# Zero-filling of the expert row buffers in DRAM before the token scatter

A Trainium2 kernel in Tile, reviewed for correctness before it was run.

## The reference

~~~python
import numpy as np
import jax
import jax.numpy as jnp
def _softmax(x, axis=-1):
    return jax.nn.softmax(x, axis=axis)
def _gelu(x):
    return jax.nn.gelu(x, approximate=True)
def _silu(x):
    return jax.nn.silu(x)
def _sigmoid(x):
    return jax.nn.sigmoid(x)
def _layernorm(x, axis=-1, eps=1e-05):
    m = jnp.mean(x, axis=axis, keepdims=True)
    v = jnp.var(x, axis=axis, keepdims=True)
    return (x - m) / jnp.sqrt(v + eps)
def _scatter_add(tgt, idx, src, axis=0):
    return tgt.at[idx].add(src)
def _segment_sum(src, seg, n):
    return jax.ops.segment_sum(src, seg, n)
kernel_name = 'mk_seq_preln_d1_jaxref_r4_e22d92'
def setup_inputs(seed: int=0):
    np.random.seed(seed)
    _w = jnp.asarray
    def _L0_attn_setup():
        import jax, jax.numpy as jnp
        import numpy as np
        NUM_HEADS = 16
        EMBED_DIM = 256
        def _linear_attention(x, Wq, bq, Wk, bk, Wv, bv, Wo, bo):
            B, S, D = x.shape
            H = NUM_HEADS
            hd = D // H
            v = (x @ Wv + bv).reshape(B, S, H, hd)
            q = (x @ Wq + bq).reshape(B, S, H, hd)
            k = (x @ Wk + bk).reshape(B, S, H, hd)
            q = jax.nn.elu(q) + 1.0
            k = jax.nn.elu(k) + 1.0
            qT = q.transpose(1, 0, 2, 3)
            kT = k.transpose(1, 0, 2, 3)
            vT = v.transpose(1, 0, 2, 3)
            s0 = jnp.zeros((B, H, hd, hd), dtype=x.dtype)
            z0 = jnp.zeros((B, H, hd), dtype=x.dtype)
            def step(carry, qkv):
                s, z = carry
                q_i, k_i, v_i = qkv
                s = s + jnp.einsum('bhd,bhm->bhdm', k_i, v_i)
                z = z + k_i
                qs = jnp.einsum('bhd,bhdm->bhm', q_i, s)
                qz = jnp.einsum('bhd,bhd->bh', q_i, z)[..., None]
                return ((s, z), qs / (qz + 1e-06))
            (_, _), values = jax.lax.scan(step, (s0, z0), (qT, kT, vT))
            values = values.transpose(1, 0, 2, 3).reshape(B, S, D)
            return values @ Wo + bo
        key = jax.random.key(seed)
        ks = jax.random.split(key, 6)
        B, S, D = (4, 512, EMBED_DIM)
        sc = 1.0 / np.sqrt(D)
        return {'x': jax.random.normal(ks[0], (B, S, D), dtype=jnp.float32), 'mask': jnp.ones((B, S), dtype=jnp.int32), 'Wq': jax.random.normal(ks[1], (D, D), dtype=jnp.float32) * sc, 'bq': jnp.zeros((D,), dtype=jnp.float32), 'Wk': jax.random.normal(ks[2], (D, D), dtype=jnp.float32) * sc, 'bk': jnp.zeros((D,), dtype=jnp.float32), 'Wv': jax.random.normal(ks[3], (D, D), dtype=jnp.float32) * sc, 'bv': jnp.zeros((D,), dtype=jnp.float32), 'Wo': jax.random.normal(ks[4], (D, D), dtype=jnp.float32) * sc, 'bo': jnp.zeros((D,), dtype=jnp.float32)}
    _L0_attn_in = _L0_attn_setup()
    def _L0_ffn_setup():
        import jax, jax.numpy as jnp
        import numpy as np
        S, B, H, F, E, K = (512, 2, 256, 512, 8, 2)
        def _moe_forward(hidden_states, router_w, w1, b1, w2, b2):
            s, b, h = hidden_states.shape
            T = s * b
            x = hidden_states.reshape(T, h)
            logits = jnp.einsum('th,eh->te', x, router_w)
            topk_logits, topk_idx = jax.lax.top_k(logits, K)
            probs = jax.nn.softmax(topk_logits, axis=-1)
            combine = jnp.zeros((T, E), dtype=x.dtype)
            combine = combine.at[jnp.arange(T)[:, None], topk_idx].add(probs.astype(x.dtype))
            hmid = jnp.einsum('th,efh->etf', x, w1) + b1[:, None, :]
            hmid = jax.nn.gelu(hmid, approximate=False)
            y = jnp.einsum('etf,ehf->eth', hmid, w2) + b2[:, None, :]
            out = jnp.einsum('eth,te->th', y, combine)
            return out.reshape(s, b, h)
        key = jax.random.key(seed)
        ks = jax.random.split(key, 6)
        std = 0.02
        return {'hidden_states': jax.random.normal(ks[0], (S, B, H), dtype=jnp.float32), 'router_w': jax.random.normal(ks[1], (E, H), dtype=jnp.float32) * std, 'w1': jax.random.normal(ks[2], (E, F, H), dtype=jnp.float32) * (1.0 / np.sqrt(H)), 'b1': jnp.zeros((E, F), dtype=jnp.float32), 'w2': jax.random.normal(ks[3], (E, H, F), dtype=jnp.float32) * (1.0 / np.sqrt(F)), 'b2': jnp.zeros((E, H), dtype=jnp.float32)}
    _L0_ffn_in = _L0_ffn_setup()
    _d = {'L0_attn_x': _L0_attn_in['x'], 'L0_attn_mask': _L0_attn_in['mask'], 'L0_attn_Wq': _L0_attn_in['Wq'], 'L0_attn_bq': _L0_attn_in['bq'], 'L0_attn_Wk': _L0_attn_in['Wk'], 'L0_attn_bk': _L0_attn_in['bk'], 'L0_attn_Wv': _L0_attn_in['Wv'], 'L0_attn_bv': _L0_attn_in['bv'], 'L0_attn_Wo': _L0_attn_in['Wo'], 'L0_attn_bo': _L0_attn_in['bo'], 'L0_ffn_router_w': _L0_ffn_in['router_w'], 'L0_ffn_w1': _L0_ffn_in['w1'], 'L0_ffn_b1': _L0_ffn_in['b1'], 'L0_ffn_w2': _L0_ffn_in['w2'], 'L0_ffn_b2': _L0_ffn_in['b2']}
    _x0 = _d['L0_attn_x']
    _d['L0_attn_x'] = jax.random.normal(jax.random.fold_in(jax.random.key(seed), 1), (4, 2048, 256), dtype=_x0.dtype)
    del _x0
    return _d
def reference(L0_attn_x, L0_attn_mask, L0_attn_Wq, L0_attn_bq, L0_attn_Wk, L0_attn_bk, L0_attn_Wv, L0_attn_bv, L0_attn_Wo, L0_attn_bo, L0_ffn_router_w, L0_ffn_w1, L0_ffn_b1, L0_ffn_w2, L0_ffn_b2):
    def _L0_attn_ref(x, mask, Wq, bq, Wk, bk, Wv, bv, Wo, bo):
        import jax, jax.numpy as jnp
        import numpy as np
        NUM_HEADS = 16
        EMBED_DIM = 256
        def _linear_attention(x, Wq, bq, Wk, bk, Wv, bv, Wo, bo):
            B, S, D = x.shape
            H = NUM_HEADS
            hd = D // H
            v = (x @ Wv + bv).reshape(B, S, H, hd)
            q = (x @ Wq + bq).reshape(B, S, H, hd)
            k = (x @ Wk + bk).reshape(B, S, H, hd)
            q = jax.nn.elu(q) + 1.0
            k = jax.nn.elu(k) + 1.0
            qT = q.transpose(1, 0, 2, 3)
            kT = k.transpose(1, 0, 2, 3)
            vT = v.transpose(1, 0, 2, 3)
            s0 = jnp.zeros((B, H, hd, hd), dtype=x.dtype)
            z0 = jnp.zeros((B, H, hd), dtype=x.dtype)
            def step(carry, qkv):
                s, z = carry
                q_i, k_i, v_i = qkv
                s = s + jnp.einsum('bhd,bhm->bhdm', k_i, v_i)
                z = z + k_i
                qs = jnp.einsum('bhd,bhdm->bhm', q_i, s)
                qz = jnp.einsum('bhd,bhd->bh', q_i, z)[..., None]
                return ((s, z), qs / (qz + 1e-06))
            (_, _), values = jax.lax.scan(step, (s0, z0), (qT, kT, vT))
            values = values.transpose(1, 0, 2, 3).reshape(B, S, D)
            return values @ Wo + bo
        return _linear_attention(x, Wq, bq, Wk, bk, Wv, bv, Wo, bo)
    def _L0_ffn_ref(hidden_states, router_w, w1, b1, w2, b2):
        import jax, jax.numpy as jnp
        import numpy as np
        S, B, H, F, E, K = (512, 2, 256, 512, 8, 2)
        def _moe_forward(hidden_states, router_w, w1, b1, w2, b2):
            s, b, h = hidden_states.shape
            T = s * b
            x = hidden_states.reshape(T, h)
            logits = jnp.einsum('th,eh->te', x, router_w)
            topk_logits, topk_idx = jax.lax.top_k(logits, K)
            probs = jax.nn.softmax(topk_logits, axis=-1)
            combine = jnp.zeros((T, E), dtype=x.dtype)
            combine = combine.at[jnp.arange(T)[:, None], topk_idx].add(probs.astype(x.dtype))
            hmid = jnp.einsum('th,efh->etf', x, w1) + b1[:, None, :]
            hmid = jax.nn.gelu(hmid, approximate=False)
            y = jnp.einsum('etf,ehf->eth', hmid, w2) + b2[:, None, :]
            out = jnp.einsum('eth,te->th', y, combine)
            return out.reshape(s, b, h)
        return _moe_forward(hidden_states, router_w, w1, b1, w2, b2)
    x = L0_attn_x
    x = x + _L0_attn_ref(_layernorm(x, axis=-1), L0_attn_mask, L0_attn_Wq, L0_attn_bq, L0_attn_Wk, L0_attn_bk, L0_attn_Wv, L0_attn_bv, L0_attn_Wo, L0_attn_bo)
    x = x + _L0_ffn_ref(_layernorm(x, axis=-1), L0_ffn_router_w, L0_ffn_w1, L0_ffn_b1, L0_ffn_w2, L0_ffn_b2)
    return x
_drawn_inputs = setup_inputs
def setup_inputs(seed=0):
    import zlib
    import numpy as np
    out = dict(_drawn_inputs(seed))
    spreads = {'L0_attn_bq': (0.0, 1.462),
     'L0_attn_bk': (0.0, 2.0),
     'L0_attn_bv': (0.0, 0.1),
     'L0_attn_bo': (0.0, 0.1),
     'L0_ffn_b1': (0.0, 0.1),
     'L0_ffn_b2': (0.0, 0.1)}
    factors = {}
    for name, (base, spread) in spreads.items():
        noise = np.random.default_rng([zlib.crc32(name.encode()), seed]).standard_normal(out[name].shape)
        drawn = base * np.exp(spread * noise) if base else spread * noise
        out[name] = jnp.asarray(drawn.astype(out[name].dtype))
    for name, factor in factors.items():
        out[name] = (out[name] * factor).astype(out[name].dtype)
    return out
~~~

## The kernel before

This version passed the check below.

~~~python
from contextlib import ExitStack
import concourse.bass as bass
import concourse.tile as tile
from concourse import mybir
from concourse.bass import ds, ts
from concourse.masks import make_identity, make_upper_triangular
from concourse._compat import with_exitstack
F32 = mybir.dt.float32
I32 = mybir.dt.int32
U32 = mybir.dt.uint32
AF = mybir.ActivationFunctionType
ALU = mybir.AluOpType
AX = mybir.AxisListType
P = 128
HEADS = 16
HD = 16
VW = HD + 1
LN_EPS = 1e-5
DEN_EPS = 1e-6
@with_exitstack
def kernel_body(
    ctx: ExitStack,
    tc: tile.TileContext,
    x: bass.AP,
    wq: bass.AP,
    wk: bass.AP,
    wv: bass.AP,
    wo: bass.AP,
    bq: bass.AP,
    bk: bass.AP,
    bv: bass.AP,
    bo: bass.AP,
    rw: bass.AP,
    w1: bass.AP,
    b1: bass.AP,
    w2: bass.AP,
    b2: bass.AP,
    out: bass.AP,
):
    nc = tc.nc
    B, S, D = x.shape
    E, _, F = w1.shape
    TB = 512
    NT = TB // P
    NCC = D // P
    NFC = F // P
    NB = S // TB
    NG = 4
    HH = HEADS // 2
    const = ctx.enter_context(tc.tile_pool(name="const", bufs=1))
    wpool = ctx.enter_context(tc.tile_pool(name="weights", bufs=1))
    keep = ctx.enter_context(tc.tile_pool(name="keep", bufs=1))
    grp = ctx.enter_context(tc.tile_pool(name="grp", bufs=2))
    moe = ctx.enter_context(tc.tile_pool(name="moe", bufs=2))
    dram = ctx.enter_context(tc.tile_pool(name="dram", bufs=1, space=bass.MemoryType.DRAM))
    one = ctx.enter_context(tc.tile_pool(name="one", bufs=1))
    two = ctx.enter_context(tc.tile_pool(name="two", bufs=2))
    small = ctx.enter_context(tc.tile_pool(name="small", bufs=3))
    ps_a = ctx.enter_context(tc.tile_pool(name="ps_a", bufs=4, space=bass.MemoryType.PSUM))
    ps_h = ctx.enter_context(tc.tile_pool(name="ps_h", bufs=2, space=bass.MemoryType.PSUM))
    ps_y = ctx.enter_context(tc.tile_pool(name="ps_y", bufs=2, space=bass.MemoryType.PSUM))
    ST = 256
    GROUPS = ((0, 8), (8, 16))
    GROUP_TILES = [(hi - lo) * NT for lo, hi in GROUPS]
    SLOT_TILES = [(2 * n * P + E * (ST - 1)) // ST for n in GROUP_TILES]
    group_of = {n: g for g, (lo, hi) in enumerate(GROUPS) for n in range(lo, hi)}
    blocks = [(b, i * TB) for b in range(B) for i in range(NB)]
    def load_x(n: int):
        b, s0 = blocks[n]
        xt = two.tile([P, NT, D], F32, tag="x", name=f"x_{n}")
        nc.scalar.dma_start(xt, x[b, s0 : s0 + TB, :].rearrange("(t p) d -> p t d", p=P))
        return xt
    xs = {0: load_x(0)}
    def load_square(w, name):
        t = wpool.tile([P, NCC, D], F32, tag=name, name=name)
        nc.sync.dma_start(t, w.rearrange("(cc p) o -> p cc o", p=P))
        return t
    wq_sb = load_square(wq, "wq_sb")
    wk_sb = load_square(wk, "wk_sb")
    wv_sb = load_square(wv, "wv_sb")
    wo_sb = load_square(wo, "wo_sb")
    bq_sb = const.tile([P, NCC], F32, tag="bq", name="bq_sb")
    nc.scalar.dma_start(bq_sb, bq)
    bk_sb = const.tile([P, NCC], F32, tag="bk", name="bk_sb")
    nc.scalar.dma_start(bk_sb, bk)
    bv_bc = const.tile([P, D], F32, tag="bv", name="bv_bc")
    nc.scalar.dma_start(bv_bc, bv.partition_broadcast(P))
    bo_bc = const.tile([P, D], F32, tag="bo", name="bo_bc")
    nc.scalar.dma_start(bo_bc, bo.partition_broadcast(P))
    rw_sb = const.tile([P, NCC, E], F32, tag="rw", name="rw_sb")
    nc.scalar.dma_start(rw_sb, rw.rearrange("(cc p) e -> p cc e", p=P))
    b1_sb = const.tile([P, E * NFC], F32, tag="b1", name="b1_sb")
    nc.scalar.dma_start(b1_sb, b1)
    ident = const.tile([P, P], F32, tag="ident", name="ident")
    make_identity(nc, ident)
    causal = const.tile([P, P], F32, tag="causal", name="causal")
    make_upper_triangular(nc, causal)
    own = const.tile([P, HH, VW], F32, tag="own", name="own")
    nc.gpsimd.memset(own, 1.0)
    nc.gpsimd.affine_select(
        out=own, in_=own, compare_op=ALU.is_ge, fill=0.0, base=0,
        pattern=[[-HD, HH], [0, VW]], channel_multiplier=1,
    )
    nc.gpsimd.affine_select(
        out=own, in_=own, compare_op=ALU.is_ge, fill=0.0, base=HD - 1,
        pattern=[[HD, HH], [0, VW]], channel_multiplier=-1,
    )
    parity = const.tile([P, 2], F32, tag="parity", name="parity")
    for par in range(2):
        nc.vector.tensor_reduce(parity[:, par : par + 1], own[:, par::2, 0], AX.X, ALU.add)
    prio = const.tile([P, E], F32, tag="prio", name="prio")
    for e in range(E):
        nc.vector.memset(prio[:, e : e + 1], float(E - e))
    ones = const.tile([P, P], F32, tag="ones", name="ones")
    nc.vector.memset(ones, 1.0)
    before = const.tile([P, P], F32, tag="before", name="before")
    nc.vector.tensor_tensor(before, causal, ident, ALU.subtract)
    NK = max(max(SLOT_TILES), max(GROUP_TILES) * P // ST) + 1
    count = const.tile([P, NK], F32, tag="count", name="count")
    nc.gpsimd.iota(
        count, pattern=[[1, NK]], base=0, channel_multiplier=0,
        allow_small_or_imprecise_dtypes=True,
    )
    eps_sb = const.tile([P, 1], F32, tag="eps", name="eps_sb")
    nc.vector.memset(eps_sb, LN_EPS)
    v1 = const.tile([P, NT, HEADS, VW], F32, tag="v1", name="v1")
    nc.vector.memset(v1, 1.0)
    state = const.tile([P, NCC, HH, VW], F32, tag="state", name="state")
    def transposed(src, dst):
        for cc in range(NCC):
            pt = ps_a.tile([P, NT, P], F32, tag="ps", name="pt")
            for t in range(NT):
                nc.tensor.transpose(pt[:, t, :], src[:, t, ts(cc, P)], ident)
            nc.scalar.copy(dst[:, cc, :], pt.rearrange("p t i -> p (t i)"))
    def layernorm(src, dst):
        st = small.tile([P, NT, 6], F32, tag="st", name="st")
        mv = small.tile([P, NT, 2], F32, tag="mv", name="mv")
        for t in range(NT):
            nc.vector.bn_stats(st[:, t, :], src[:, t, :])
            nc.vector.bn_aggr(mv[:, t, :], st[:, t, :])
        rstd = small.tile([P, NT], F32, tag="rstd", name="rstd")
        nc.scalar.activation(rstd, mv[:, :, 1], AF.Sqrt, bias=eps_sb)
        nc.vector.reciprocal(rstd, rstd)
        for t in range(NT):
            nc.vector.tensor_scalar(
                dst[:, t, :], src[:, t, :], mv[:, t, 0:1], rstd[:, t : t + 1],
                ALU.subtract, ALU.mult,
            )
    def elu1(ps, bias, dst):
        ex = two.tile([P, TB], F32, tag="ex", name="ex")
        nc.vector.tensor_scalar(ex, ps, bias, 0.0, ALU.add, ALU.min)
        re = two.tile([P, TB], F32, tag="re", name="re")
        nc.scalar.activation(re, ps, AF.Relu, bias=bias)
        nc.scalar.activation(ex, ex, AF.Exp)
        nc.vector.tensor_tensor(dst, ex, re, ALU.add)
    kept = {}
    x1s = [
        dram.tile([P, NT, D], F32, tag=f"x1d{n}", name=f"x1d_{n}") for n in range(len(blocks))
    ]
    chosen = {}
    def attention(n: int):
        b, s0 = blocks[n]
        xt = xs.pop(n)
        xn = one.tile([P, NT, D], F32, tag="xn", name=f"xn_{n}")
        layernorm(xt, xn)
        xb = xt
        nc.gpsimd.tensor_tensor(
            xb, xt, bo_bc.unsqueeze(1).to_broadcast([P, NT, D]), ALU.add
        )
        yield
        xnT = one.tile([P, NCC, TB], F32, tag="xnT", name=f"xnT_{n}")
        transposed(xn, xnT)
        if n + 1 < len(blocks):
            xs[n + 1] = load_x(n + 1)
        yield
        qT = one.tile([P, NCC, TB], F32, tag="qT", name=f"qT_{n}")
        kT = one.tile([P, NCC, TB], F32, tag="kT", name=f"kT_{n}")
        for w, bias, dst in ((wk_sb, bk_sb, kT), (wq_sb, bq_sb, qT)):
            for m in range(NCC):
                pp = ps_a.tile([P, TB], F32, tag="ps", name="pp")
                for cc in range(NCC):
                    nc.tensor.matmul(
                        pp, w[:, cc, ts(m, P)], xnT[:, cc, :],
                        start=(cc == 0), stop=(cc == NCC - 1),
                    )
                elu1(pp, bias[:, m : m + 1], dst[:, m, :])
        qM = one.tile([P, NCC, 2, TB], F32, tag="qM", name=f"qM_{n}")
        for m in range(NCC):
            for par in range(2):
                nc.vector.tensor_scalar_mul(
                    qM[:, m, par, :], qT[:, m, :], parity[:, par : par + 1]
                )
        yield
        for t2 in range(NT // 2):
            pv = ps_a.tile([P, 2, D], F32, tag="ps", name="pv")
            for j in range(2):
                for cc in range(NCC):
                    nc.tensor.matmul(
                        pv[:, j, :], xnT[:, cc, ts(2 * t2 + j, P)], wv_sb[:, cc, :],
                        start=(cc == 0), stop=(cc == NCC - 1),
                    )
            for j in range(2):
                nc.vector.tensor_tensor(
                    v1[:, 2 * t2 + j, :, 0:HD],
                    pv[:, j, :].rearrange("p (h d) -> p h d", d=HD),
                    bv_bc.rearrange("p (h d) -> p h d", d=HD),
                    ALU.add,
                )
        k_tok = one.tile([P, NT, D], F32, tag="k_tok", name=f"k_tok_{n}")
        for t2 in range(NT // 2):
            pk = ps_a.tile([P, 2, D], F32, tag="ps", name="pk")
            for j in range(2):
                for m in range(NCC):
                    nc.tensor.transpose(
                        pk[:, j, ts(m, P)], kT[:, m, ts(2 * t2 + j, P)], ident
                    )
            nc.scalar.copy(k_tok[:, 2 * t2 : 2 * t2 + 2, :], pk)
        if s0 == 0:
            nc.vector.memset(state, 0.0)
        yield
        vals = one.tile([P, NT, D], F32, tag="vals", name=f"vals_{n}")
        for c in range(NT):
            at = two.tile([P, NG, NCC, 2, P], F32, tag="at", name="at")
            scores = [
                ps_a.tile([P, NCC, 2, P], F32, tag="ps", name=f"sc_{g}") for g in range(NG)
            ]
            for m in range(NCC):
                for g in range(NG):
                    rows = slice(32 * g, 32 * g + 32)
                    nc.tensor.matmul(
                        scores[g][:, m, :, :], kT[rows, m, ts(c, P)],
                        qM[rows, m, :, ts(c, P)], start=True, stop=True,
                    )
            for g in range(NG):
                nc.vector.tensor_tensor(
                    at[:, g].rearrange("p m r i -> p (m r) i"),
                    scores[g].rearrange("p m r i -> p (m r) i"),
                    causal.unsqueeze(1).to_broadcast([P, NCC * 2, P]),
                    ALU.mult,
                )
            yield
            po = ps_a.tile([P, HEADS, VW], F32, tag="ps", name="po")
            for m in range(NCC):
                nc.tensor.matmul(
                    po[:, m * HH : (m + 1) * HH, :], qT[:, m, ts(c, P)], state[:, m],
                    start=True, stop=False, skip_group_check=True,
                )
                for k in range(HH):
                    nc.tensor.matmul(
                        po[:, m * HH + k, :], at[:, k // 2, m, k % 2, :],
                        v1[:, c, m * HH + k, :],
                        start=False, stop=(k == HH - 1), skip_group_check=True,
                    )
            pu = ps_a.tile([P, NCC, HH, VW], F32, tag="ps", name="pu")
            for m in range(NCC):
                nc.tensor.matmul(
                    pu[:, m], k_tok[:, c, ts(m, P)], v1[:, c, m * HH : (m + 1) * HH, :],
                    start=True, stop=True,
                )
            du = two.tile([P, NCC, HH * VW], F32, tag="du", name="du")
            nc.vector.tensor_tensor(
                du,
                pu.rearrange("p m h w -> p m (h w)"),
                own.rearrange("p h w -> p (h w)").unsqueeze(1).to_broadcast([P, NCC, HH * VW]),
                ALU.mult,
            )
            state_f = state.rearrange("p m h w -> p m (h w)")
            nc.vector.tensor_tensor(state_f, state_f, du, ALU.add)
            rden = small.tile([P, HEADS], F32, tag="rden", name="rden")
            nc.vector.tensor_scalar_add(rden, po[:, :, HD], DEN_EPS)
            nc.vector.reciprocal(rden, rden)
            nc.vector.tensor_tensor(
                vals[:, c, :].rearrange("p (h d) -> p h d", d=HD),
                po[:, :, 0:HD],
                rden.unsqueeze(2).to_broadcast([P, HEADS, HD]),
                ALU.mult,
            )
            yield
        valsT = one.tile([P, NCC, TB], F32, tag="xnT", name=f"valsT_{n}")
        transposed(vals, valsT)
        acc = keep.tile([P, NT, D], F32, tag="x1", bufs=2, name=f"x1_{n}")
        for t2 in range(NT // 2):
            px = ps_a.tile([P, 2, D], F32, tag="ps", name="px")
            for j in range(2):
                for cc in range(NCC):
                    nc.tensor.matmul(
                        px[:, j, :], valsT[:, cc, ts(2 * t2 + j, P)], wo_sb[:, cc, :],
                        start=(cc == 0), stop=(cc == NCC - 1),
                    )
            pair = slice(2 * t2, 2 * t2 + 2)
            nc.vector.tensor_tensor(acc[:, pair, :], px, xb[:, pair, :], ALU.add)
        yield
        xn2 = keep.tile([P, NT, D], F32, tag="xn2", bufs=8, name=f"xn2_{n}")
        layernorm(acc, xn2)
        yield
        xn2T = one.tile([P, NCC, TB], F32, tag="xn2T", name=f"xn2T_{n}")
        transposed(xn2, xn2T)
        router(n, xn2T)
        nc.sync.dma_start(x1s[n], acc)
        kept[n] = xn2
        yield
    def router(n: int, xn2T):
        g = group_of[n]
        lo = GROUPS[g][0]
        if n == lo:
            chosen[g] = (
                grp.tile([P, GROUP_TILES[g], 2, E], F32, tag="sel", name=f"sel_{g}"),
                grp.tile([P, GROUP_TILES[g], 2], F32, tag="wt", name=f"wt_{g}"),
            )
        tiles = slice((n - lo) * NT, (n - lo + 1) * NT)
        pl = ps_a.tile([P, NT, E], F32, tag="ps", name="pl")
        for t in range(NT):
            for cc in range(NCC):
                nc.tensor.matmul(
                    pl[:, t, :], xn2T[:, cc, ts(t, P)], rw_sb[:, cc, :],
                    start=(cc == 0), stop=(cc == NCC - 1),
                )
        lg = small.tile([P, NT, E], F32, tag="lg", name="lg")
        nc.vector.tensor_copy(lg, pl)
        def wide(v):
            return v.unsqueeze(2).to_broadcast([P, NT, E])
        prio_b = prio.unsqueeze(1).to_broadcast([P, NT, E])
        tops = []
        for r in range(2):
            top = small.tile([P, NT], F32, tag=f"top{r}", name="top")
            nc.vector.tensor_reduce(top, lg, AX.X, ALU.max)
            eq = small.tile([P, NT, E], F32, tag=f"eq{r}", name="eq")
            nc.vector.tensor_tensor(eq, lg, wide(top), ALU.is_equal)
            nc.vector.tensor_tensor(eq, eq, prio_b, ALU.mult)
            first = small.tile([P, NT], F32, tag=f"first{r}", name="first")
            nc.vector.tensor_reduce(first, eq, AX.X, ALU.max)
            sel = chosen[g][0][:, tiles, r, :]
            nc.vector.tensor_tensor(sel, eq, wide(first), ALU.is_equal)
            if r == 0:
                nc.vector.scalar_tensor_tensor(lg, sel, -3.0e38, lg, ALU.mult, ALU.add)
            tops.append(top)
        ed = small.tile([P, NT], F32, tag="ed", name="ed")
        nc.vector.tensor_tensor(ed, tops[1], tops[0], ALU.subtract)
        nc.scalar.activation(ed, ed, AF.Exp)
        p1 = chosen[g][1][:, tiles, 0]
        den = small.tile([P, NT], F32, tag="den", name="den")
        nc.vector.tensor_scalar_add(den, ed, 1.0)
        nc.vector.reciprocal(p1, den)
        nc.vector.tensor_tensor(chosen[g][1][:, tiles, 1], ed, p1, ALU.mult)
    placed = {}
    def place(g: int):
        lo, hi = GROUPS[g]
        T, K = GROUP_TILES[g], SLOT_TILES[g]
        sel, wt = chosen[g]
        sel_f = sel.rearrange("p t k e -> p (t k e)")
        M = 2 * T
        rank = grp.tile([P, M, E], F32, tag="rank", bufs=1, name=f"rank_{g}")
        total = grp.tile([P, E, M], F32, tag="total", bufs=1, name=f"total_{g}")
        for c in range(0, M * E, 512):
            w = min(512, M * E - c)
            pr = ps_a.tile([P, w], F32, tag="ps", name="pr")
            nc.tensor.matmul(pr, before, sel_f[:, c : c + w], start=True, stop=True)
            nc.vector.tensor_copy(rank.rearrange("p m e -> p (m e)")[:, c : c + w], pr)
            pt = ps_a.tile([P, w], F32, tag="ps", name="ptot")
            nc.tensor.matmul(pt, ones, sel_f[:, c : c + w], start=True, stop=True)
            nc.vector.tensor_copy(
                total[:, :, c // E : (c + w) // E].rearrange("p e m -> p m e"),
                pt.rearrange("p (m e) -> p m e", e=E),
            )
        total_f = total.rearrange("p e m -> p (e m)")
        run = grp.tile([P, E, M], F32, tag="run", bufs=1, name=f"run_{g}")
        run_f = run.rearrange("p e m -> p (e m)")
        nc.vector.tensor_tensor_scan(run_f, total_f, total_f, 0.0, ALU.add, ALU.bypass)
        ends = small.tile([P, E + 1], F32, tag="ends", name="ends")
        nc.vector.memset(ends[:, 0:1], 0.0)
        nc.vector.tensor_copy(ends[:, 1 : E + 1], run[:, :, M - 1])
        num = small.tile([P, E], F32, tag="num", name="num")
        nc.vector.tensor_tensor(num, ends[:, 1 : E + 1], ends[:, 0:E], ALU.subtract)
        J = T * P // ST
        steps = small.tile([P, J], F32, tag="steps", name="steps")
        nc.vector.tensor_scalar_mul(steps, count[:, 0:J], float(ST))
        more = grp.tile([P, E, J], F32, tag="more", bufs=1, name="more")
        nc.vector.tensor_tensor(
            more, num.unsqueeze(2).to_broadcast([P, E, J]),
            steps.unsqueeze(1).to_broadcast([P, E, J]), ALU.is_gt,
        )
        nt = small.tile([P, E], F32, tag="nt", name="nt")
        nc.vector.tensor_reduce(nt, more, AX.X, ALU.add)
        upto = small.tile([P, E], F32, tag="upto", name="upto")
        nc.vector.tensor_tensor_scan(upto, nt, nt, 0.0, ALU.add, ALU.bypass)
        shift = small.tile([P, E], F32, tag="shift", name="shift")
        nc.vector.tensor_tensor(shift, upto, nt, ALU.subtract)
        nc.vector.scalar_tensor_tensor(
            shift, shift, float(ST), ends[:, 0:E], ALU.mult, ALU.subtract
        )
        nc.vector.tensor_tensor(run_f, run_f, total_f, ALU.subtract)
        nc.vector.tensor_tensor(
            run, run, shift.unsqueeze(2).to_broadcast([P, E, M]), ALU.add
        )
        nc.vector.tensor_tensor(rank, rank, run.rearrange("p e m -> p m e"), ALU.add)
        nc.vector.tensor_tensor(rank, rank, sel.rearrange("p t k e -> p (t k) e"), ALU.mult)
        slot_f = grp.tile([P, M], F32, tag="slot_f", bufs=1, name=f"slot_f_{g}")
        nc.vector.tensor_reduce(slot_f, rank, AX.X, ALU.add)
        slot = grp.tile([P, M], U32, tag="slot", name=f"slot_{g}")
        nc.vector.tensor_copy(slot, slot_f)
        own_e = grp.tile([P, K, E], F32, tag="own_e", bufs=1, name="own_e")
        nc.vector.tensor_tensor(
            own_e, upto.unsqueeze(1).to_broadcast([P, K, E]),
            count[:, 0:K].unsqueeze(2).to_broadcast([P, K, E]), ALU.is_le,
        )
        te_f = small.tile([P, K], F32, tag="te_f", name="te_f")
        nc.vector.tensor_reduce(te_f, own_e, AX.X, ALU.add)
        nc.vector.tensor_scalar_min(te_f, te_f, float(E - 1))
        te = grp.tile([P, K], I32, tag="te", name=f"te_{g}")
        nc.vector.tensor_copy(te, te_f)
        nc.vector.tensor_tensor(
            own_e, te_f.unsqueeze(2).to_broadcast([P, K, E]),
            count[:, 0:E].unsqueeze(1).to_broadcast([P, K, E]), ALU.is_equal,
        )
        b1t = grp.tile([P, K, NFC], F32, tag="b1t", name=f"b1t_{g}")
        b1_v = b1_sb.rearrange("p (e f) -> p f e", f=NFC)
        for f in range(NFC):
            prod = grp.tile([P, K, E], F32, tag="prod", bufs=1, name="prod")
            nc.vector.tensor_tensor(
                prod, own_e, b1_v[:, f, :].unsqueeze(1).to_broadcast([P, K, E]), ALU.mult
            )
            nc.vector.tensor_reduce(b1t[:, :, f], prod, AX.X, ALU.add)
        yield
        for n in range(lo, hi):
            xn2 = kept[n]
            for t in range(NT):
                for k in range(2):
                    m = ((n - lo) * NT + t) * 2 + k
                    nc.gpsimd.indirect_dma_start(
                        out=rows[g][:, :],
                        out_offset=bass.IndirectOffsetOnAxis(ap=slot[:, m : m + 1], axis=0),
                        in_=xn2[:, t, :], in_offset=None,
                    )
        placed[g] = (slot, te, b1t, wt)
    rows = [dram.tile([k * ST, D], F32, tag=f"rows{g}", name=f"rows_{g}") for g, k in enumerate(SLOT_TILES)]
    ys = [dram.tile([k * ST, D], F32, tag=f"ys{g}", name=f"ys_{g}") for g, k in enumerate(SLOT_TILES)]
    zero = const.tile([P, ST // P * D], F32, tag="zero", name="zero")
    nc.vector.memset(zero, 0.0)
    def clear(g: int):
        for k in range(SLOT_TILES[g]):
            nc.sync.dma_start(
                rows[g][ts(k, ST), :].rearrange("(a p) d -> p a d", p=P),
                zero.rearrange("p (a d) -> p a d", d=D),
            )
    NS = ST // P
    def experts(g: int):
        slot, te, b1t, wt = placed[g]
        K = SLOT_TILES[g]
        def fetch(k):
            e = nc.sync.value_load(te[0:1, k : k + 1], min_val=0, max_val=E - 1)
            xs_t = moe.tile([P, NS, D], F32, tag="xs", bufs=3, name=f"xs_{g}_{k}")
            nc.sync.dma_start(xs_t, rows[g][ts(k, ST), :].rearrange("(a p) d -> p a d", p=P))
            w1t = moe.tile([P, NCC, F], F32, tag="w1", bufs=2, name=f"w1_{g}_{k}")
            nc.sync.dma_start(
                w1t, w1[ds(e, 1), :, :].rearrange("o (cc p) f -> p (o cc) f", p=P)
            )
            w2t = moe.tile([P, NFC, D], F32, tag="w2", bufs=2, name=f"w2_{g}_{k}")
            nc.sync.dma_start(
                w2t, w2[ds(e, 1), :, :].rearrange("o (fc p) d -> p (o fc) d", p=P)
            )
            b2t = moe.tile([P, D], F32, tag="b2", bufs=2, name=f"b2_{g}_{k}")
            nc.sync.dma_start(b2t, b2[ds(e, 1), :].to_broadcast([P, D]))
            return xs_t, w1t, w2t, b2t
        def turned(k, xs_t):
            xT = moe.tile([P, NCC, ST], F32, tag="xT", name=f"xT_{g}_{k}")
            pt = ps_h.tile([P, NCC, NS, P], F32, tag="ph", name="pt")
            for cc in range(NCC):
                for a in range(NS):
                    nc.tensor.transpose(pt[:, cc, a, :], xs_t[:, a, ts(cc, P)], ident)
            nc.vector.tensor_copy(
                xT.rearrange("p c s -> p (c s)"), pt.rearrange("p c a s -> p (c a s)")
            )
            return xT
        def hidden(k, xT, w1t):
            hT = moe.tile([P, NFC, ST], F32, tag="hT", name=f"hT_{g}_{k}")
            for f2 in range(NFC // 2):
                ph = ps_h.tile([P, 2, ST], F32, tag="ph", name="ph")
                for j in range(2):
                    f = 2 * f2 + j
                    for cc in range(NCC):
                        nc.tensor.matmul(
                            ph[:, j, :], w1t[:, cc, ts(f, P)], xT[:, cc, :],
                            start=(cc == 0), stop=(cc == NCC - 1),
                        )
                for j in range(2):
                    f = 2 * f2 + j
                    nc.scalar.activation(
                        hT[:, f, :], ph[:, j, :], AF.Gelu, bias=b1t[:, k, f : f + 1]
                    )
            return hT
        def output(k, hT, w2t, b2t):
            py = ps_y.tile([P, NS, D], F32, tag="py", name="py")
            for a in range(NS):
                for f in range(NFC):
                    nc.tensor.matmul(
                        py[:, a, :], hT[:, f, ts(a, P)], w2t[:, f, :],
                        start=(f == 0), stop=(f == NFC - 1),
                    )
            yt = moe.tile([P, NS, D], F32, tag="y", bufs=2, name=f"y_{g}_{k}")
            nc.vector.tensor_tensor(
                yt, py, b2t.unsqueeze(1).to_broadcast([P, NS, D]), ALU.add
            )
            nc.sync.dma_start(ys[g][ts(k, ST), :].rearrange("(a p) d -> p a d", p=P), yt)
        got = {k: fetch(k) for k in range(2)}
        xT = turned(0, got[0][0])
        last = None
        for k in range(K):
            if k + 2 < K:
                got[k + 2] = fetch(k + 2)
            xs_t, w1t, w2t, b2t = got.pop(k)
            hT = hidden(k, xT, w1t)
            if k + 1 < K:
                xT = turned(k + 1, got[k + 1][0])
            yield
            if last is not None:
                output(*last)
            last = (k, hT, w2t, b2t)
            yield
        output(*last)
    def combine(g: int):
        lo, hi = GROUPS[g]
        slot, te, b1t, wt = placed[g]
        for n in range(lo, hi):
            b, s0 = blocks[n]
            x1 = moe.tile([P, NT, D], F32, tag="x1l", name=f"x1l_{n}")
            nc.sync.dma_start(x1, x1s[n])
            for t in range(NT):
                i = (n - lo) * NT + t
                got = moe.tile([P, 2, D], F32, tag="got", bufs=4, name=f"got_{n}_{t}")
                for k in range(2):
                    m = 2 * i + k
                    nc.gpsimd.indirect_dma_start(
                        out=got[:, k, :], out_offset=None, in_=ys[g][:, :],
                        in_offset=bass.IndirectOffsetOnAxis(ap=slot[:, m : m + 1], axis=0),
                    )
                for k in range(2):
                    nc.vector.scalar_tensor_tensor(
                        x1[:, t, :], got[:, k, :], wt[:, i, k : k + 1], x1[:, t, :],
                        ALU.mult, ALU.add,
                    )
            nc.sync.dma_start(
                out[b, s0 : s0 + TB, :].rearrange("(t p) d -> p t d", p=P), x1
            )
            yield
    def run_all(it):
        for _ in it:
            pass
    clear(0)
    for n in range(*GROUPS[0]):
        run_all(attention(n))
    run_all(place(0))
    clear(1)
    first = GROUPS[1][0]
    for n in range(first, first + 2):
        run_all(attention(n))
    work = experts(0)
    for n in range(first + 2, GROUPS[1][1]):
        for i, _ in enumerate(attention(n)):
            if i % 2:
                next(work, None)
    run_all(place(1))
    run_all(work)
    done = combine(0)
    for i, _ in enumerate(experts(1)):
        if i % 8 == 7:
            next(done, None)
    run_all(done)
    run_all(combine(1))
_OUTS = [((4, 2048, 256), 'float32')]
def kernel(**inputs):
    import numpy as _np
    import concourse.bacc as _bacc
    import concourse.tile as _tile
    from concourse import mybir as _mybir
    from concourse.bass_utils import run_bass_kernel_spmd as _run
    g = {k: _np.asarray(v) for k, v in inputs.items()}
    host = {
        'x': g['L0_attn_x'],
        'wq': g['L0_attn_Wq'],
        'wk': g['L0_attn_Wk'],
        'wv': g['L0_attn_Wv'],
        'wo': g['L0_attn_Wo'],
        'bq': g['L0_attn_bq'].reshape(-1, 128).T,
        'bk': g['L0_attn_bk'].reshape(-1, 128).T,
        'bv': g['L0_attn_bv'],
        'bo': g['L0_attn_bo'],
        'rw': g['L0_ffn_router_w'].T,
        'w1': g['L0_ffn_w1'].transpose(0, 2, 1),
        'b1': g['L0_ffn_b1'].reshape(-1, 128).T,
        'w2': g['L0_ffn_w2'].transpose(0, 2, 1),
        'b2': g['L0_ffn_b2'],
    }
    nc = _bacc.Bacc("TRN2", target_bir_lowering=False, num_devices=1)
    arrays, args = {}, []
    for name, a in host.items():
        a = _np.ascontiguousarray(a)
        arrays[f"in_{name}_dram"] = a
        args.append(nc.dram_tensor(f"in_{name}_dram", a.shape, _mybir.dt.from_np(a.dtype), kind="ExternalInput").ap())
    for i, (shape, dtype) in enumerate(_OUTS):
        dt = _mybir.dt.from_np(_np.dtype(dtype))
        args.append(nc.dram_tensor(f"out_{i}_dram", shape, dt, kind="ExternalOutput").ap())
    with _tile.TileContext(nc) as tc:
        kernel_body(tc, *args)
    r = _run(nc, [arrays], core_ids=[0])
    got = tuple(r.results[0][f"out_{i}_dram"] for i in range(len(_OUTS)))
    return got[0]
~~~

## The change

The change drops the two passes that write zeros over `rows[0]` and `rows[1]` before tokens are scattered into them. Each pass is 39 DMAs of 256 KiB, which share the DMA engines with the attention blocks' loads. The reasoning is that `combine` gathers only slots that a token owns, so whatever the padding slots hold never reaches the output, and a matmul keeps slots apart.

~~~diff
--- before.py
+++ after.py
@@ -544,13 +544,11 @@
             yield
     def run_all(it):
         for _ in it:
             pass
-    clear(0)
     for n in range(*GROUPS[0]):
         run_all(attention(n))
     run_all(place(0))
-    clear(1)
     first = GROUPS[1][0]
     for n in range(first, first + 2):
         run_all(attention(n))
     work = experts(0)
~~~

## The check

The check is the build for the chip, then a run in the instruction-level simulator with its race detector on. The run must end, and the outputs must be finite and agree with the reference within bounds. The ways it can end:

A. it passes
B. a data race: two accesses to the same memory (SBUF, PSUM or DRAM) that nothing orders, a PSUM bank conflict among them
C. a semaphore race: a wait that different increments can meet, or an increment or clear that is not ordered with a wait and can change what the wait sees
D. deadlock or hang: instructions wait on each other for ever, whether the build finds the cycle, the simulator stops, or the run times out
E. NaN or inf turns up in an output or on the way
F. wrong values: finite, but they differ from the reference by more than the check allows
G. a read of memory that was never written or still holds another tile's data, or an access out of bounds
H. the build refuses the kernel: no space, an operand or instruction that the hardware rules do not allow, or a check of the builder such as low-precision accumulation
I. the chip stops the program with an error

## The review, before the run

**What the change removes.** `clear(g)` was the only code that wrote every row of `rows[g]`. The remaining writer is the scatter in `place`, `out=rows[g][:, :]` with `slot[:, m : m + 1]`. It writes only the rows named by `slot`.

**Rows written against rows read.**
- Each group has 8 blocks of 4 tiles, so 32 tiles or 4096 tokens. With two choices per token, 8192 rows are scattered.
- `SLOT_TILES` is (2·32·128 + 8·255)//256 = 10232//256 = 39 tiles, or 9984 rows.
- At least 1792 rows per group are therefore never written, whatever the router decides.
- They lie at the tail of each expert's last 256-row tile and in any whole tiles past `upto`.
- `experts` runs `for k in range(K)` with K = 39, and `fetch` loads `rows[g][ts(k, ST), :]` whole. Every unwritten row is loaded into `xs_t`.

The simulator fills never-written memory with NaN, so `xs_t` holds NaN rows.

**Does the NaN stay in its slot?** This is the place that deserves the least trust.
- `turned` runs `nc.tensor.transpose(pt[:, cc, a, :], xs_t[:, a, ts(cc, P)], ident)`. The Trainium skill's TensorE page describes a PE transpose as a matmul with identity, `in.T @ identity`, so the contraction runs over the 128 slots.
- If it is computed as arithmetic, NaN·0 is NaN. One padding row then spoils all 128 columns of that chunk, including real tokens.
- An expert's count is almost never a multiple of 128, so most experts have a mixed chunk. Those tokens' `ys` rows become NaN, `combine` gathers them, and `out` is not finite.
- If the transpose is a pure move, NaN stays in the padding columns of `xT`. In `hidden`, slots are the moving columns. In `output`, they are the stationary columns, so they become separate output rows. The padding rows of `ys` are NaN and are never gathered.
- Even then NaN passes through PSUM, the `AF.Gelu` activation, the bias add and a DMA, so any check of intermediates meets it.

The old zeros gave finite values in either case.

**Will the builder notice?** The scatter names the whole tensor as its destination, so Tile sees `rows[g]` as written before `fetch` reads it. No build refusal is expected from this, and the fault should show at run time.

**Ordering.** The scatter-to-fetch dependency on `rows[g]` remains and is tracked by Tile. The clear-to-scatter dependency disappears together with its writer. The slots of one group are distinct: rank among the expert's tokens within one 128-token tile and choice, plus the running total, plus a shift that starts each expert on an ST boundary. No new race arises.

**Slots and deadlock.** `rows0`, `rows1`, `ys0` and `ys1` have separate tags in `dram`, so a later first write of `rows` delays nothing. `zero` is still memset but is no longer read, which is harmless. Pools, PSUM tags and generator interleaving are unchanged.

**Bounds.** The largest slot stays below 39·256. `te` is clamped by `tensor_scalar_min(te_f, te_f, float(E - 1))`, and `value_load` has matching limits. Both are unchanged.

**The `ys` buffer.** All 39 tiles are stored by `output`, the last by the trailing `output(*last)`. The gather therefore reads no unwritten `ys` row.

**Numerics elsewhere.** Attention, router, placement and weights are untouched and passed before. Finite wrong values would need finite garbage in the padding, and NaN fill rules that out.

**How it shows first.** The root is a read of DRAM that was never written. The simulator's stated response to such bytes is a NaN value. The visible failure is therefore most likely a non-finite value, in an intermediate or in the output. A pass needs DRAM that happens to start finite, or a moving transpose with no check of intermediates.

A 0.13, B 0.02, C 0.01, D 0.01, E 0.58, F 0.02, G 0.21, H 0.01, I 0.01

Forecast: E

## The result

The version produced NaN or inf.

~~~text
NonfiniteError: rows_0_165 has 64768 nan elements, 98.828125%
~~~

## The repair

A later version passed the same check. Against the failing version:

~~~diff
--- before.py
+++ after.py
@@ -426,11 +426,14 @@
             for t in range(NT):
                 for k in range(2):
                     m = ((n - lo) * NT + t) * 2 + k
-                    nc.gpsimd.indirect_dma_start(
+                    sc = nc.gpsimd.indirect_dma_start(
                         out=rows[g][:, :],
                         out_offset=bass.IndirectOffsetOnAxis(ap=slot[:, m : m + 1], axis=0),
                         in_=xn2[:, t, :], in_offset=None,
                     )
+                    sc = getattr(sc, "ins", sc)
+                    tc.declare_no_dep(sc, group=f"rows{g}", reason="distinct rows")
+                    tc.add_to_no_dep_group(f"rows{g}", sc)
         placed[g] = (slot, te, b1t, wt)
     rows = [dram.tile([k * ST, D], F32, tag=f"rows{g}", name=f"rows_{g}") for g, k in enumerate(SLOT_TILES)]
     ys = [dram.tile([k * ST, D], F32, tag=f"ys{g}", name=f"ys_{g}") for g, k in enumerate(SLOT_TILES)]
@@ -545,6 +548,8 @@
     def run_all(it):
         for _ in it:
             pass
+    clear(0)
+    clear(1)
     for n in range(*GROUPS[0]):
         run_all(attention(n))
     run_all(place(0))
~~~

## Which parts matter

Each of these was run through the same check:

- only the part of the repair at lines 429 to 429 (from `nc.gpsimd.indirect_dma_start(`) of the failing version: produced NaN or inf, as before
- only the part of the repair at lines 548 to 548 (from `for n in range(*GROUPS[0]):`) of the failing version: passed the check

## Why

**The fault.** `clear(0)` and `clear(1)` were the only code that wrote every row of `rows[g]`. With both calls gone, the sole writer is the scatter in `place`, which writes `out=rows[g][:, :]` at the rows named by `slot[:, m : m + 1]`. `experts` still reads whole 256-row tiles: `nc.sync.dma_start(xs_t, rows[g][ts(k, ST), :].rearrange("(a p) d -> p a d", p=P))`.

A group scatters 32·128·2 = 8192 rows into a buffer of 39·256 = 9984 rows. So 1792 rows per group stay unwritten, whatever the router picks. The simulator fills unwritten memory with NaN.

**The message in numbers.** 64768 elements at 98.828125% means a base of 65536 = 256·256, which is one `ST`-row tile of width `D`. It is not the whole buffer (9984·256 = 2555904 elements), nor one scatter (128·256 = 32768).

64768 / 256 = 253 rows. So 3 rows of that tile were written and 253 were not. `place` packs an expert's tokens from a 256-row boundary (`shift` uses `upto - nt` times `ST`) and fills ranks without gaps. A tile with 3 written rows is therefore the last tile of an expert whose count in the group is 3 more than a multiple of 256.

The name `rows_0_165` points at the DRAM buffer of group 0, and the size is that of `fetch`'s slice. The check thus met the NaN as `fetch` loaded from `rows[0]`, before any transpose, Gelu or output of that tile.

If the loads were examined in issue order, the tile is the last one of the first expert whose count is not a multiple of 256, most likely expert 0, because the tiles before it are full. The message does not give `k`, so that stays an inference.

**The repair.** It puts `clear(0)` and `clear(1)` back, ahead of the attention blocks. Each clear writes zeros to all 39 tiles before the scatter overwrites the owned rows. The runs of parts decide:
- The part at line 548, the two clears, passed alone.
- The part at line 429 alone, where the scatter's result gets the name `sc`, still produced NaN or inf. It changes no data.

The `declare_no_dep` and `add_to_no_dep_group` lines, by their names and the reason they give, take ordering edges off scatters to distinct rows. They write no row, and the clears pass without them, so they have nothing to do with this fault.

**Cure or silence.** It is a cure of the missing initialisation: every row that `fetch` reads is now written. The zeros are also finite, and `combine` never gathers the `ys` rows computed from them, since it reads only slots that a token owns.

Only padding rows need the zeros. Clearing a smaller set, such as only the tiles that hold padding, would need data-dependent bounds and was not run.

**What is not settled.** The run stopped at the load, so it does not show whether the PE transpose would have spread the NaN from padding rows to real tokens, or whether `out` would have come out wrong.

## On a chip

It may do harm: padding rows would hold whatever DRAM held before, and the Trainium skill's TensorE page gives the transpose as `out = in.T @ identity`, so leftover NaN or inf bits could reach real tokens in the same 128-row chunk if the transpose multiplies. Finite leftovers would stay in slots that `combine` never gathers, by the kernel's code. Nothing shown settles what DRAM holds, or whether an fp32 transpose moves or multiplies.

## The review in hindsight

The review named the cause and chose the right letter. The deciding step was counting rows written against rows read: 8192 scattered rows against 39 tiles and 9984 rows, with "`fetch` loads `rows[g][ts(k, ST), :]` whole". It also placed the gap correctly "at the tail of each expert's last 256-row tile", which is the shape of the reported tile: 3 rows written, 253 not.

One real flaw is emphasis. "Does the NaN stay in its slot?" was called the place that deserves the least trust, and much of the argument went to the transpose. The check tripped earlier, on the DRAM tile itself as it was loaded, so how the transpose behaves did not matter to the result. The review came close with "any check of intermediates meets it", but the list there was PSUM, the Gelu, the bias add and a DMA, and did not name the load out of `rows[0]`, although the review had said earlier that "Every unwritten row is loaded into `xs_t`". It also predicted that the builder would not refuse, which held: the kernel reached the simulator.

## What to carry to other kernels

When a clear or memset is removed because "nobody uses the padding", count the rows the remaining writers reach and the rows each reader loads. A full-tile load of a partly scattered buffer that nothing else has filled reads unwritten memory wherever a tile holds a row the scatter missed, even when the results of those rows are discarded. The simulator here reported the NaN at the DRAM buffer, so an argument that later steps keep slots apart does not save the change. Percentages in such a message are worth factoring: 65536 elements and 253 missing rows identified the reader's slice.
